# A change to a kernel

A Trainium2 kernel in raw Bass. Each change is traced through the code before it is run; then its result is given, and at the end why.

## The inputs

From the reference program:

~~~python
kernel_name = 'mk_seq_postln_d1_jaxref_r8_b9e803'
~~~

The reference program's inputs, by name, type and shape:

~~~text
L0_attn_input_embeds: bfloat16 [4, 1024, 128]
L0_attn_Wq: bfloat16 [1024, 128]
L0_attn_bq: bfloat16 [1024]
L0_attn_Wk: bfloat16 [1024, 128]
L0_attn_bk: bfloat16 [1024]
L0_attn_Wv: bfloat16 [1024, 128]
L0_attn_bv: bfloat16 [1024]
L0_attn_Wo: bfloat16 [128, 1024]
L0_attn_bo: bfloat16 [128]
L0_ffn_w12: float32 [8, 256, 128]
L0_ffn_w3: float32 [8, 128, 128]
L0_ffn_shared_w1: float32 [512, 128]
L0_ffn_shared_w2: float32 [512, 128]
L0_ffn_shared_w3: float32 [128, 512]
L0_ffn_router_w: float32 [8, 128]
L0_ffn_expert_bias: float32 [8]
~~~

## The kernel

This version passes the check below. Parts that the changes do not touch are left out, as marked.

~~~python
from contextlib import ExitStack
import numpy as np
import concourse.bass as bass
from concourse import mybir
F32 = mybir.dt.float32
F32R = mybir.dt.float32r
BF16 = mybir.dt.bfloat16
ALU = mybir.AluOpType
ACT = mybir.ActivationFunctionType
AX = mybir.AxisListType
P = 128
NB, S, D = 4, 1024, 128
NH, DH = 16, 64
PAIRS = NH // 2
NT = NB * S // P
KT = S // P
NE, FH = 8, 128
NSH = 4
NBLK = NE + NSH
GT = 4
NG = NT // GT
EPS = 1e-5
SCALE = DH ** -0.5
BODIES = NB * PAIRS // 2
LEAD = 12
# ... lines 26 to 34 stand in the diff
    if t % 2 == 0 and not last:
        at.update({0: ("q", 0), 2: ("q", 1), 4: ("k", 0), 6: ("k", 1)})
    if not (last and t == 3):
        at[10] = ("m", 0)
    if t % 2 == 0 and not (last and t == 2):
        at.update({12: ("v", 0), 14: ("v", 1)})
    return at
def is_static(x):
    return isinstance(x, int)
def build(nc, a, out):
    ctx = ExitStack()
    with ctx:
        def sb(name, shape, dt):
            return ctx.enter_context(nc.sbuf_tensor(name, shape, dt))
        def sem(name):
            return ctx.enter_context(nc.semaphore(name))
        ARENA = NT * NH * DH
        arena = sb("arena", [P, ARENA + NH * DH], BF16)
# ... lines 53 to 59 stand in the diff
        xtok = sb("xtok", [P, NT, D], BF16)
        wqkv = sb("wqkv", [P, 3, NH * DH], BF16)
        wq, wk, wv = (wqkv[:, k, :] for k in range(3))
        bq = sb("bq", [P, PAIRS], BF16)
        bk = sb("bk", [P, PAIRS], BF16)
        bqf = sb("bqf", [P, PAIRS], F32)
        bkf = sb("bkf", [P, PAIRS], F32)
        bv = sb("bv", [1, NH * DH], BF16)
        bo = sb("bo", [1, D], BF16)
        wo = sb("wo", [P, PAIRS, D], BF16)
        w3 = wqkv[:].rearrange("p a n -> p (a n)").bitcast(F32).rearrange("p (b d) -> p b d", b=NBLK)
        w_hi = sb("w_hi", [P, 2 * NBLK, FH], F32R)
        w_lo = sb("w_lo", [P, 2 * NBLK, FH], F32R)
        rw = sb("rw", [P, 3, NE], BF16)
        rw_rest = sb("rw_rest", [P, 2, NE], F32)
        ebias = sb("ebias", [P, NE], F32)
        earlier = sb("earlier", [P, NE, NE], F32)
        cos = sb("cos", [P, S], BF16)
# ... lines 78 to 84 stand in the diff
        qk_swap = sb("qk_swap", [P, 2, S], BF16)
        qk_cos = sb("qk_cos", [P, 2, S], BF16)
        qk_rope = sb("qk_rope", [P, 2, S], BF16)
        vt = sb("vt", [P, 2, KT, 2, DH + 1], BF16)
        prob = sb("prob", [P, PBUF, HALF], BF16)
        nmax = sb("nmax", [P, 2, KT], F32)
        nmax_hl = sb("nmax_hl", [P, 2, 2 * KT], BF16)
        nmax_t = sb("nmax_t", [2 * KT, P], BF16)
# ... lines 93 to 109 stand in the diff
            qk_rope[:].rearrange("p a s -> p (a s)").bitcast(F32)[:, NT * NE * k:NT * NE * (k + 1)]
            .rearrange("p (t e) -> p t e", t=NT) for k in range(4))
        above = aug_f[:, 0:NT * NE * NE].rearrange("p (t e f) -> p t e f", t=NT, e=NE)
        equal = aug_g[:, 0:NT * NE * NE].rearrange("p (t e f) -> p t e f", t=NT, e=NE)
        silu = prob[:].rearrange("p a s -> p (a s)").bitcast(F32)[:, 0:1024].rearrange("p (a s) -> p a s", a=2)
        acc = sb("acc", [P, 2, D], F32)
        pS = ctx.enter_context(nc.psum_tensor("pS", [P, 2, 512], F32))
        pY = ctx.enter_context(nc.psum_tensor("pY", [P, 2, 512], F32))
        ring = ctx.enter_context(nc.psum_tensor("ring", [P, 2, 1024], F32))
        odd = pY[:, 1, :]
        o_view = pY[:, 0, 0:4 * (DH + 1)].rearrange("p (q c) -> p q c", q=4)
        odd_m = pY[0:2 * KT, 1, 0:P // 2].bitcast(BF16)
# ... lines 122 to 124 left out
        ld_w = sem("ld_w")
# ... lines 126 to 143 left out
        mrow_in = sem("mrow_in")
        swap_in = sem("swap_in")
        aug_in = sem("aug_in")
        bias_done = sem("bias_done")
        cos_done = sem("cos_done")
        sin_done = sem("sin_done")
        rope_done = sem("rope_done")
# ... lines 151 to 166 stand in the diff
        x1t_b = sem("x1t_b")
        logit_full = sem("logit_full")
        eneg_done = sem("eneg_done")
        rt = sem("rt")
        h_full = sem("h_full")
        silu_done = sem("silu_done")
# ... lines 173 to 181 stand in the diff
        ZROW = DH + 2
        @block.sync
        def _(sp):
            sp.dma_start(wq, a["wqT"]).then_inc(ld_qk, 16)
            sp.dma_start(xT[:, 0:S], a["xT"][:, 0:S]).then_inc(ld_qk, 16)
            sp.dma_start(bq[:], a["bqT"]).then_inc(ld_qk, 16)
            sp.dma_start(bk[:], a["bkT"]).then_inc(ld_qk, 16)
            sp.dma_start(wk, a["wkT"]).then_inc(ld_qk, 16)
            sp.dma_start(cos[:], a["cos"]).then_inc(ld_rope, 16)
            sp.dma_start(sin[:], a["sin"]).then_inc(ld_rope, 16)
            def swap():
                for qk in range(2):
                    for r in range(4):
                        s = r ^ 1
                        sp.dma_start(qk_swap[32 * r:32 * r + 32, qk, :],
                                     qk_raw[32 * s:32 * s + 32, qk, :]).then_inc(swap_in, 16)
            def spread(par):
                for h in range(2):
                    sp.dma_start(q_aug[ROWS[h], par, h, :], qk_rope[ROWS[h], 0, :]).then_inc(aug_in, 16)
                    sp.dma_start(k_aug[ROWS[h], par, h, :], qk_rope[ROWS[h], 1, :]).then_inc(aug_in, 16)
                    sp.dma_start(q_aug[MROW[h]:MROW[h] + 2, par, h, :],
                                 k_aug[ZROW:ZROW + 2, par, 0, :]).then_inc(aug_in, 16)
            def maxima(par, h):
                for part in range(2):
                    sp.dma_start(q_aug[MROW[h] + part:MROW[h] + part + 1, par, h, :],
                                 nmax_t[KT * part:KT * part + KT, :]).then_inc(mrow_in, 16)
            sp.wait_ge(rope0, 2)
            swap()
            sp.dma_start(wv, a["wvT"]).then_inc(ld_v, 16)
            sp.dma_start(bv[:], a["bv"]).then_inc(ld_v, 16)
            sp.dma_start(ident[:], a["ident"]).then_inc(ld_id, 16)
            sp.wait_ge(aug_zero, 1)
            sp.wait_ge(rope0, 8)
            spread(0)
            sp.dma_start(xT[:, S:], a["xT"][:, S:]).then_inc(ld_qk, 16)
            sp.wait_ge(bias_done, 2)
            swap()
            sp.wait_ge(misc_done, PRO_EVACS)
            maxima(0, 0)
# ... lines 221 to 227 stand in the diff
            def body(j, last=False):
                evacs = j * BODY_EVACS + PRO_EVACS
                for t in range(4):
                    g = j * 4 + t
                    n = j * 2 + t // 2
                    order = sorted(odd_products(t, last).items())
                    if t % 2 == 0 and not (last and t == 2):
                        if not (is_static(j) and j == 0 and t == 0):
# ... lines 236 to 249 stand in the diff
            body(BODIES - 1, True)
            sp.wait_ge(misc_done, (BODIES - 1) * BODY_EVACS + PRO_EVACS + 5)
# ... lines 252 to 259 stand in the diff
                mm = pe.matmul(ring[:, r, half * 512:half * 512 + 512], q_aug[:, par, h, q * P:q * P + P],
                               k_aug[:, par, h, half * 512:half * 512 + 512], start=True, stop=True)
                if half:
                    mm.then_inc(score_full, 1)
            def qk_mm(kind, half, n_b, n_p):
                w = wq if kind == "q" else wk
                pe.matmul(odd, w[:, bass.ts(n_p, P)], xT[:, bass.ds(n_b * S + half * 512, 512)],
                          start=True, stop=True).then_inc(misc_full, 1)
            def v_mm(half, n_b, n_p):
                for k in range(4):
                    o = pY[:, 1, k * P:k * P + P]
                    pe.matmul(o, xT[:, bass.ds(n_b * S + half * 512 + k * P, P)], wv[:, bass.ts(n_p, P)],
                              start=True, stop=False, skip_group_check=True)
                    mm = pe.matmul(o, ones[:], bv[:, bass.ts(n_p, P)], start=False, stop=True,
                                   skip_group_check=True)
                mm.then_inc(misc_full, 1)
            def max_tr(head_par):
                pe.transpose(odd_m, nmax_hl[:, head_par, :], ident[:]).then_inc(misc_full, 1)
            def pv_mm(par, h, qh, kt):
                for q in range(4):
                    mm = pe.matmul(o_view[:, q, :], prob[:, kt, q * P:q * P + P], vt[:, par, kt, h, :],
                                   start=(kt == 0 and q == 0), stop=(kt == KT - 1), skip_group_check=True)
                mm.then_inc(pv_done, 1)
# ... lines 283 to 307 left out
            def body(j, last=False):
                evacs = j * BODY_EVACS + PRO_EVACS
                for t in range(4):
                    g = j * 4 + t
                    par, h = t // 2, t % 2
                    extra = odd_products(t, last)
                    for s in range(16):
                        qh, kt = s // 8, s % 8
                        e = g * 16 + s
                        begin = is_static(j) and j == 0 and t == 0
                        if s == 0:
                            pe.wait_ge(mrow_in, g * 32 + 32)
                        if not (begin and s < 2):
                            pe.wait_ge(exp_done, e - 1)
                        pe.matmul(pS[:, s % 2, :], k_aug[:, par, h, kt * P:kt * P + P],
                                  q_aug[:, par, h, qh * HALF:qh * HALF + HALF],
                                  start=True, stop=True).then_inc(st_full, 1)
                        m = 8 * t + s // 2 + LEAD
                        if not (last and m >= 32):
# ... lines 327 to 332 left out
                        if not (begin and qh == 0):
# ... lines 334 to 336 left out
                        for k in PV_AT.get(kt, ()):
                            if k == 0 and not (begin and qh == 0):
                                pe.wait_ge(norm_done, g * 2 + qh)
                            pv_mm(par, h, qh, k)
# ... lines 341 to 355 left out
                if last:
# ... lines 357 to 361 left out
            with pe.Fori(1, BODIES - 1) as j:
# ... lines 363 to 366 left out
            def b1_tr(T, r):
                for c in range(PAIRS):
                    mm = pe.matmul(ring[:, r, c * P:c * P + P], attn_t[:, T, c * P:c * P + P], ident[:],
                                   start=True, stop=True, skip_group_check=True)
                mm.then_inc(tr_full, 1)
            def b1_proj(T, r):
                for c in range(PAIRS):
                    pe.matmul(pY[:, r, 0:D], attn_tr[:, r, c * P:c * P + P], wo[:, c, :],
                              start=(c == 0), stop=False)
                pe.matmul(pY[:, r, 0:D], ones[:], bo[:], start=False, stop=True).then_inc(y_full, 1)
# ... lines 377 to 424 stand in the diff
                i = G * NBLK + c
                for k in range(2):
                    if not (first and c < 2):
                        pe.wait_ge((silu_done, hid_done)[k], i - 1)
                    b = 2 * c + k
                    for part in range(2):
                        mm = pe.matmul(H[c % 2][k], (w_hi, w_lo)[part][:, b, :], x1T[:, bass.ts(G, 512)],
                                       start=(part == 0), stop=(part == 1))
                mm.then_inc(h_full, 1)
            def ffn_down(G, c, gp, first):
                u, part = c // 3, c % 3
                if not (first and u == 0):
                    pe.wait_ge(ac, (G * GT + u - 1) * CHAIN + (4, 8, 9)[part])
                for b in range(4):
                    blk = part * 4 + b
                    o = Y[part][:, b * D:b * D + D] if part < 2 else Y[2][:, 0:D]
                    mm = pe.matmul(o, hid[:, gp, blk, u * P:u * P + P], w3[:, blk, :],
                                   start=(part < 2 or b == 0), stop=(part < 2 or b == 3),
                                   skip_group_check=True)
                mm.then_inc(yp_full, 1)
            def ffn_group(G, gp, first=False, second=False):
                for c in range(NBLK):
                    ffn_up(G, c, first)
                    if not first:
                        if c == 0:
                            pe.wait_ge(hid_done, G * NBLK)
                        ffn_down(G - 1, c, 1 - gp, second)
            ffn_group(0, 0, True)
            ffn_group(1, 1, False, True)
            with pe.Fori(1, NG // 2) as i:
                ffn_group(i * 2, 0)
                ffn_group(i * 2 + 1, 1)
            pe.wait_ge(hid_done, NG * NBLK)
            for c in range(NBLK):
                ffn_down(NG - 1, c, 1, False)
        @block.vector
        def _(dve):
            dve.memset(k_aug[:].rearrange("p a b s -> p (a b s)").bitcast(F32), 0.0).then_inc(memz, 1)
            dve.memset(q_aug[:].rearrange("p a b s -> p (a b s)").bitcast(F32), 0.0)
            dve.wait_ge(memz, 1)
            for h in range(2):
                ins = dve.memset(k_aug[MROW[h]:MROW[h] + 2, :, h, :], 1.0)
# ... lines 467 to 472 stand in the diff
            dve.tensor_copy(bkf[:], bk[:]).then_inc(bias_f, 1)
            dve.wait_ge(ld_rope, 32)
            dve.wait_ge(bias_f, 1)
            for k in range(2):
                dve.wait_ge(misc_done, 2 * k + 2)
                dve.tensor_scalar(qk_raw[:, k, :], qk_raw[:, k, :], (bqf, bkf)[k][:, 0:1], None,
                                  ALU.add).then_inc(rope0, 1)
            for k in range(2):
                dve.wait_ge(rope0, k + 1)
                dve.tensor_tensor(qk_cos[:, k, :], qk_raw[:, k, :], cos[:], ALU.mult).then_inc(rope0, 1)
            dve.wait_ge(swap_in, 128)
            for k in range(2):
                dve.tensor_tensor(qk_swap[:, k, :], qk_swap[:, k, :], sin[:], ALU.mult).then_inc(rope0, 1)
            for k in range(2):
                dve.wait_ge(rope0, 5 + k)
                dve.tensor_tensor(qk_rope[:, k, :], qk_cos[:, k, :], qk_swap[:, k, :], ALU.add).then_inc(rope0, 1)
            def row_max(r, hp, q, count):
                dve.wait_ge(score_full, count)
                dve.tensor_reduce(nmax[:, hp, q:q + 1], ring[:, r, :], AX.X, ALU.max,
                                  negate=True).then_inc(max_done, 1)
            def split_max(hp, head):
# ... lines 494 to 496 left out
                dve.tensor_tensor(nmax_hl[:, hp, KT:2 * KT], nmax[:, hp, :], nmax_hl[:, hp, 0:KT],
                                  ALU.subtract).then_inc(hl_done, 1)
            def normalise(half, at):
                dve.wait_ge(pv_done, half * 8 + 8)
                dve.reciprocal(recip[:], o_view[:, :, DH]).then_inc(rec_done, 1)
                dve.wait_ge(rec_done, half + 1)
                to = arena[:, bass.ds(at, 4 * NH * DH)].rearrange("p (q c) -> p q c", q=4)[:, :, 0:DH]
                dve.tensor_tensor(to, o_view[:, :, 0:DH], recip[:].unsqueeze(2).to_broadcast([P, 4, DH]),
                                  ALU.mult).then_inc(norm_done, 1)
            for m in range(LEAD):
                if m == KT:
                    split_max(0, 0)
                row_max(m % 2, m // 8, m % 8, m + 1)
            QROWS = 4 * NH * DH
# ... lines 511 to 530 stand in the diff
            with dve.Fori(1, BODIES - 1) as j:
                body(j)
            body(BODIES - 1, True)
            dve.wait_ge(ld_b, 96)
            dve.tensor_copy(rw[:, 0, :], raw_rw[:]).then_inc(r_split, 1)
            dve.wait_ge(r_split, 1)
            dve.tensor_tensor(rw_rest[:, 0, :], raw_rw[:], rw[:, 0, :], ALU.subtract).then_inc(r_split, 1)
            dve.wait_ge(r_split, 2)
            dve.tensor_copy(rw[:, 1, :], rw_rest[:, 0, :]).then_inc(r_split, 1)
            dve.wait_ge(r_split, 3)
            dve.tensor_tensor(rw_rest[:, 1, :], rw_rest[:, 0, :], rw[:, 1, :], ALU.subtract).then_inc(r_split, 1)
# ... lines 542 to 605 stand in the diff
                i = G * NBLK + c
# ... lines 607 to 659 stand in the diff
                if kind == "m":
                    act.activation(nmax_t[:], odd_m, ACT.Copy).then_inc(misc_done, 1)
                elif kind == "v":
                    act.activation(vt[:, par, 4 * half:4 * half + 4, :, 0:DH],
                                   odd.rearrange("p (k h c) -> p k h c", k=4, h=2),
                                   ACT.Copy).then_inc(misc_done, 1)
                else:
                    act.activation(qk_raw[:, 0 if kind == "q" else 1, half * 512:half * 512 + 512], odd,
                                   ACT.Copy).then_inc(misc_done, 1)
# ... lines 669 to 678 left out
            def body(j, last=False):
                evacs = j * BODY_EVACS + PRO_EVACS
                for t in range(4):
                    g = j * 4 + t
                    n = j * 2 + t // 2
                    extra = odd_products(t, last)
                    for s in range(16):
                        e = g * 16 + s
                        if not (is_static(j) and j == 0 and t == 0 and s < PBUF):
                            act.wait_ge(pv_done, e - PBUF + 1)
                        act.wait_ge(st_full, e + 1)
                        act.activation(prob[:, s % PBUF, :], pS[:, s % 2, :], ACT.Exp,
                                       scale=SCALE).then_inc(exp_done, 1)
                        if s in extra:
# ... lines 693 to 697 left out
                            if kind == "v" and half == 0 and not (is_static(j) and j == 0 and t == 0):
                                act.wait_ge(pv_done, g * 16)
                            if kind == "m":
                                act.wait_ge(mrow_in, g * 32 + 32)
                            act.wait_ge(misc_full, evacs)
                            evac(kind, half, (t // 2 + 1) % 2)
            body(0)
            with act.Fori(1, BODIES - 1) as j:
                body(j)
# ... lines 707 to 731 stand in the diff
                for c in range(NBLK):
                    i = G * NBLK + c
                    act.wait_ge(h_full, i + 1)
                    if not (first and c < 2):
                        act.wait_ge(hid_done, i - 1)
                    act.activation(silu[:, c % 2, :], H1[c % 2], ACT.Silu).then_inc(silu_done, 1)
            group(0, True)
            group(1)
# ... lines 740 to 747 stand in the diff
                col = n % PAIRS
                for k in range(2):
                    pool.tensor_tensor(qk_raw[:, k, :], qk_raw[:, k, :],
                                       (bq, bk)[k][:, bass.ds(col, 1)].to_broadcast([P, S]),
                                       ALU.add).then_inc(bias_done, 1)
                for k in range(2):
                    pool.wait_ge(bias_done, (n - 1) * 2 + 1 + k)
                    pool.tensor_tensor(qk_cos[:, k, :], qk_raw[:, k, :], cos[:], ALU.mult).then_inc(cos_done, 1)
                pool.wait_ge(swap_in, n * 128 + 128)
                for k in range(2):
                    pool.tensor_tensor(qk_swap[:, k, :], qk_swap[:, k, :], sin[:], ALU.mult).then_inc(sin_done, 1)
                if first:
# ... lines 760 to 762 left out
                for k in range(2):
                    pool.wait_ge(cos_done, (n - 1) * 2 + 1 + k)
                    pool.wait_ge(sin_done, (n - 1) * 2 + 1 + k)
                    pool.tensor_tensor(qk_rope[:, k, :], qk_cos[:, k, :], qk_swap[:, k, :],
                                       ALU.add).then_inc(rope_done, 1)
            pool.wait_ge(ld_rope, 32)
            pool.wait_ge(rope0, 8)
            pool.wait_ge(misc_done, PRO_EVACS - 1)
            rotate(1, True)
            with pool.Fori(2, NB * PAIRS) as n:
                pool.wait_ge(misc_done, (n - 2) * (BODY_EVACS // 2) + PRO_EVACS + 4)
# ... lines 774 to 782 stand in the diff
           L0_attn_Wo, L0_attn_bo, L0_ffn_w12, L0_ffn_w3, L0_ffn_shared_w1, L0_ffn_shared_w2,
           L0_ffn_shared_w3, L0_ffn_router_w, L0_ffn_expert_bias):
    import concourse.bacc as bacc
    from concourse.bass_utils import run_bass_kernel_spmd
    x = np.asarray(L0_attn_input_embeds).reshape(NB * S, D)
    bf16 = x.dtype
    freq = (1.0 / 10000.0 ** (np.arange(0, DH, 2, dtype=np.float32) / np.float32(DH))).astype(np.float32)
    angle = freq[:, None] * np.arange(S, dtype=np.float32)[None, :]
    cos, sin = np.cos(angle), np.sin(angle)
    w12 = np.asarray(L0_ffn_w12).reshape(2 * NE, FH, D)
    sw = np.stack([np.asarray(L0_ffn_shared_w1).reshape(NSH, FH, D),
                   np.asarray(L0_ffn_shared_w2).reshape(NSH, FH, D)], axis=1).reshape(2 * NSH, FH, D)
    sw3 = np.asarray(L0_ffn_shared_w3).reshape(D, NSH, FH).transpose(1, 0, 2)
    host = {
        "xT": x.T,
        "xtok": x.reshape(NT, P, D).transpose(1, 0, 2),
# ... lines 799 to 803 left out
        "bv": np.asarray(L0_attn_bv).reshape(1, NH * DH),
        "bo": np.asarray(L0_attn_bo).reshape(1, D),
        "woT": np.asarray(L0_attn_Wo).T.reshape(PAIRS, P, D).transpose(1, 0, 2),
        "w_upT": np.concatenate([w12, sw]).transpose(2, 0, 1),
        "w_downT": np.concatenate([np.asarray(L0_ffn_w3), sw3]).transpose(2, 0, 1),
        "rwT": np.asarray(L0_ffn_router_w).T,
        "ebias": np.broadcast_to(np.asarray(L0_ffn_expert_bias)[None, :], (P, NE)),
        "cos": np.concatenate([cos] * 4).astype(bf16),
        "sin": np.concatenate([-sin, sin] * 2).astype(bf16),
        "ident": np.eye(P, dtype=np.float32).astype(bf16),
        "earlier": np.broadcast_to(np.tril(np.ones((NE, NE), np.float32), -1), (P, NE, NE)),
# ... lines 815 to 821 left out
    out = nc.dram_tensor("out_dram", (NB * S, D), F32, kind="ExternalOutput").ap()
    build(nc, aps, out.rearrange("(t p) d -> p t d", p=P))
    r = run_bass_kernel_spmd(nc, [arrays], core_ids=[0])
    return r.results[0]["out_dram"].reshape(NB, S, D)
~~~

## The check

Each version is built for the chip and then run in the instruction-level simulator with its race detector on. The run must end, and the outputs must be finite and agree with the reference within bounds. A version can fail by a data race, a semaphore race, a deadlock, NaN or inf, wrong values, a read of memory that it has not written, or a refusal by the build. The simulator fills memory that was never written with NaN and refuses most reads of bytes that still belong to an earlier tile.

## Change 1, to the kernel above

~~~diff
--- before.py
+++ after.py
@@ -26,9 +26,9 @@
 PBUF = 8
 HALF = 512
 PRO_EVACS = 11
-CHAIN = NE + 4
+CHAIN = NE + 3
 BODY_EVACS = 16
-PV_AT = {4: (0, 1), 5: (2, 3), 6: (4,), 7: (5,)}
+PV_AT = {5: (0, 1), 6: (2, 3), 7: (4, 5)}
 PV_LATE = {0: (6,), 1: (7,)}
 def odd_products(t, last):
     at = {}
@@ -53,7 +53,7 @@
         attn_t = arena[:, 0:ARENA].rearrange("p (t c) -> p t c", t=NT)
         arena_f = arena[:, 0:ARENA].bitcast(F32)
         hid = arena_f[:, 0:2 * NBLK * 512].rearrange("p (g c t) -> p g c t", g=2, c=NBLK)
-        sum2 = arena_f[:, 2 * NBLK * 512:].rearrange("p (t d) -> p t d", t=NT)
+        sum2 = arena_f[:, 2 * NBLK * 512:2 * NBLK * 512 + 2 * GT * D].rearrange("p (g t d) -> p g t d", g=2, t=GT)
         raw_rw = sb("raw_rw", [P, NE], F32)
         xT = sb("xT", [P, NB * S], BF16)
         x1 = xT[:].rearrange("p (t d) -> p t d", t=NT)
@@ -78,7 +78,8 @@
         sin = sb("sin", [P, S], BF16)
         ident = sb("ident", [P, P], BF16)
         ones = sb("ones", [1, P], BF16)
-        eps = sb("eps", [P, 1], F32)
+        eps = sb("eps", [P, GT], F32)
+        power = sb("power", [P, GT], F32)
         q_aug = sb("q_aug", [P, 2, 2, S], BF16)
         k_aug = sb("k_aug", [P, 2, 2, S], BF16)
         qk_raw = sb("qk_raw", [P, 2, S], BF16)
@@ -93,17 +94,15 @@
         recip = sb("recip", [P, KT // 2], F32)
         aug_f = q_aug[:].rearrange("p a b s -> p (a b s)").bitcast(F32)
         aug_g = k_aug[:].rearrange("p a b s -> p (a b s)").bitcast(F32)
-        sum1 = sb("sum1", [P, NT, D], F32)
-        raw_w = sum1[:, 0:2 * NBLK, :]
+        raw_w = sb("raw_w", [P, 2 * NBLK, FH], F32)
+        sum1 = sb("sum1", [P, GT, D], F32)
         attn_tr = qk_raw
-        stat = sb("stat", [P, 2, 6], F32)
+        stat = sb("stat", [P, GT, 6], F32)
         spacer = sb("spacer", [P, 1], F32)
-        mv = sb("mv", [P, 2, 2], F32)
-        mv1 = sb("mv1", [P, NT, 2], F32)
-        mv2 = sb("mv2", [P, NT, 2], F32)
-        std = sb("std", [P, NT], F32)
-        rstd = sb("rstd", [P, NT], F32)
-        shift = sb("shift", [P, NT], F32)
+        mv = sb("mv", [P, GT, 2], F32)
+        var = sb("var", [P, GT], F32)
+        rstd = sb("rstd", [P, GT], F32)
+        shift = sb("shift", [P, GT], F32)
         x1T = sb("x1T", [P, NB * S], F32R)
         x1Tb = qk_cos[:].rearrange("p a s -> p (a s)")
         sig, sel, rank, gate = (
@@ -151,16 +150,15 @@
         rope0 = sem("rope0")
         w_split = sem("w_split")
         r_split = sem("r_split")
-        phase_b = sem("phase_b")
         tr_full = sem("tr_full")
         tr_done = sem("tr_done")
         y_full = sem("y_full")
         sum1_done = sem("sum1_done")
         stat_done = sem("stat_done")
         mv_done = sem("mv_done")
-        mvc_done = sem("mvc_done")
-        ln = sem("ln")
-        std_done = sem("std_done")
+        rstd_done = sem("rstd_done")
+        var_done = sem("var_done")
+        shift_done = sem("shift_done")
         x1_done = sem("x1_done")
         x1t_full = sem("x1t_full")
         x1t_r = sem("x1t_r")
@@ -173,9 +171,8 @@
         hid_done = sem("hid_done")
         yp_full = sem("yp_full")
         ac = sem("ac")
-        ln2 = sem("ln2")
         out_ready = sem("out_ready")
-        stored = sem("stored")
+        stored = [sem("stored_even"), sem("stored_odd")]
         block = ctx.enter_context(nc.Block())
         ROWS = [slice(0, DH), slice(DH, P)]
         MROW = [DH, 0]
@@ -221,7 +218,7 @@
             sp.dma_start(xtok[:], a["xtok"]).then_inc(ld_b, 16)
             sp.dma_start(bo[:], a["bo"]).then_inc(ld_b, 16)
             sp.dma_start(wo[:], a["woT"]).then_inc(ld_b, 16)
-            sp.dma_start(raw_w, a["w_upT"]).then_inc(ld_w, 16)
+            sp.dma_start(raw_w[:], a["w_upT"]).then_inc(ld_w, 16)
             sp.dma_start(raw_rw[:], a["rwT"]).then_inc(ld_b, 16)
             sp.dma_start(ebias[:], a["ebias"]).then_inc(ld_b, 16)
             sp.dma_start(earlier[:], a["earlier"]).then_inc(ld_b, 16)
@@ -236,14 +233,14 @@
                             sp.wait_ge(st_full, g * 16)
                         sp.wait_ge(rope_done, n * 2 + 2)
                         spread((t // 2 + 1) % 2)
-                    if t % 2 == 0 and not last:
-                        sp.wait_ge(bias_done, n * 2 + 4)
-                        swap()
                     for i, (_, (kind, _)) in enumerate(order):
                         if kind == "m":
                             sp.wait_ge(misc_done, evacs + i + 1)
                             maxima(((t + 1) % 4) // 2, (t + 1) % 2)
                     evacs = evacs + len(order)
+                    if t % 2 == 0 and not last:
+                        sp.wait_ge(bias_done, n * 2 + 4)
+                        swap()
             body(0)
             with sp.Fori(1, BODIES - 1) as j:
                 body(j)
@@ -252,8 +249,9 @@
             sp.dma_start(w3, a["w_downT"]).then_inc(ld_w3, 16)
             for g in range(NG):
                 sp.wait_ge(out_ready, g + 1)
-                sp.dma_start(out[:, g * GT:(g + 1) * GT, :], sum2[:, g * GT:(g + 1) * GT, :]).then_inc(stored, 16)
-            sp.wait_ge(stored, 16 * NG)
+                sp.dma_start(out[:, g * GT:(g + 1) * GT, :], sum2[:, g % 2, :, :]).then_inc(stored[g % 2], 16)
+            for par in range(2):
+                sp.wait_ge(stored[par], 16 * (NG // 2))
         @block.tensor
         def _(pe):
             def score_mm(r, par, h, q, half):
@@ -377,48 +375,55 @@
             pe.wait_ge(max_done, NB * NH * KT)
             pe.wait_ge(misc_done, (BODIES - 1) * BODY_EVACS + PRO_EVACS + 5)
             b1_tr(0, 0)
-            def b1_body(i, first, last):
-                for u in range(2):
-                    T = i * 2 + u
-                    if not (last and u == 1):
-                        if not (first and u == 0):
-                            pe.wait_ge(tr_done, T)
-                        b1_tr(T + 1, (u + 1) % 2)
-                    pe.wait_ge(tr_done, T + 1)
-                    if not first:
-                        pe.wait_ge(sum1_done, T - 1)
-                    b1_proj(T, u)
-            b1_body(0, True, False)
-            with pe.Fori(1, NT // 2 - 1) as i:
-                b1_body(i, False, False)
-            b1_body(NT // 2 - 1, False, True)
-            pe.wait_ge(r_split, 5)
-            pe.wait_ge(sum1_done, NT)
-            def x1_group(G):
+            def x1_tr():
                 for u in range(GT):
-                    if u == 0:
-                        pe.wait_ge(x1_done, G * GT + GT)
-                        if not is_static(G):
-                            pe.wait_ge(x1t_b, G)
-                            pe.wait_ge(x1t_r, G)
-                    mm = pe.matmul(ring[:, 0, u * P:u * P + P], x1[:, G * GT + u, :], ident[:],
+                    mm = pe.matmul(pS[:, 0, u * P:u * P + P], x1[:, x1_at[0] * GT + u, :], ident[:],
                                    start=True, stop=True, skip_group_check=True)
                 mm.then_inc(x1t_full, 1)
+            x1_at = [0]
+            def router(G):
                 pe.wait_ge(x1t_b, G + 1)
                 for u in range(GT):
                     for part in range(3):
-                        mm = pe.matmul(pY[:, 0, bass.ds((G * GT + u) * NE, NE)],
+                        mm = pe.matmul(pS[:, 1, bass.ds((G * GT + u) * NE, NE)],
                                        x1Tb[:, u * P:u * P + P], rw[:, part, :],
                                        start=(part == 0), stop=(part == 2), skip_group_check=True)
                 mm.then_inc(logit_full, 1)
-            x1_group(0)
-            with pe.Fori(1, NG) as G:
-                x1_group(G)
+            def b1_group(G, last=False):
+                begin = is_static(G) and G == 0
+                for u in range(GT):
+                    T = G * GT + u
+                    if not (last and u == GT - 1):
+                        if not (begin and u == 0):
+                            pe.wait_ge(tr_done, T)
+                        b1_tr(T + 1, (u + 1) % 2)
+                    if u == 0 and not (is_static(G) and G < 2):
+                        router(G - 2)
+                    if u == 2 and not begin:
+                        pe.wait_ge(x1_done, G)
+                        x1_at[0] = G - 1
+                        x1_tr()
+                    pe.wait_ge(tr_done, T + 1)
+                    if not (begin and u < 2):
+                        pe.wait_ge(sum1_done, T - 1)
+                    b1_proj(T, u % 2)
+            pe.wait_ge(r_split, 5)
+            b1_group(0)
+            b1_group(1)
+            with pe.Fori(2, NG - 1) as G:
+                b1_group(G)
+            b1_group(NG - 1, True)
+            router(NG - 2)
+            pe.wait_ge(x1_done, NG)
+            x1_at[0] = NG - 1
+            x1_tr()
+            router(NG - 1)
             pe.wait_ge(w_split, 2)
             pe.wait_ge(ld_w3, 16)
             pe.wait_ge(x1t_r, NG)
             pe.wait_ge(x1t_b, NG)
             pe.wait_ge(eneg_done, 1)
+            pe.wait_ge(sum1_done, NT)
             Y = [pY[:, 0, :], pY[:, 1, :], ring[:, 1, 512:1024]]
             H = [(pS[:, 0, :], pS[:, 1, :]), (ring[:, 0, 0:512], ring[:, 0, 512:1024])]
             def ffn_up(G, c, first):
@@ -467,6 +472,7 @@
             ins.then_inc(aug_zero, 1)
             dve.memset(ones[:], 1.0)
             dve.memset(eps[:], EPS)
+            dve.memset(power[:], -0.5)
             dve.memset(vt[:, :, :, :, DH:DH + 1], 1.0).then_inc(consts, 1)
             dve.wait_ge(ld_qk, 80)
             dve.tensor_copy(bqf[:], bq[:])
@@ -511,20 +517,25 @@
             def body(j, last=False):
                 here = j // 4 * (KT * NH * DH) + j % 4 * (4 * DH)
                 before = (j - 1) // 4 * (KT * NH * DH) + (j - 1) % 4 * (4 * DH)
-                if not is_static(j):
-                    here, before = dve.snap(here), dve.snap(before)
+                def ahead(x):
+                    return x if is_static(x) else dve.snap(x)
+                here, before = ahead(here), ahead(before)
                 for t in range(4):
                     g = j * 4 + t
                     for u in range(KT):
                         m = 8 * t + u + LEAD
+                        if u == 0 and not (is_static(j) and j == 0 and t == 0):
+                            at = ahead((here + (t - 1) * DH if t else before + 3 * DH) + QROWS)
+                        if u == 4:
+                            at = ahead(here + t * DH)
                         if not (last and m >= 32):
                             row_max(m % 2, (m // 8) % 2, m % 8, j * 32 + m + 1)
                         if u == 0 and not (is_static(j) and j == 0 and t == 0):
-                            normalise(g * 2 - 1, (here + (t - 1) * DH if t else before + 3 * DH) + QROWS)
+                            normalise(g * 2 - 1, at)
                         if u == 3 and not (last and t == 3):
                             split_max((t + 1) % 2, g + 1)
                         if u == 4:
-                            normalise(g * 2, here + t * DH)
+                            normalise(g * 2, at)
                 if last:
                     normalise(g * 2 + 1, here + 3 * DH + QROWS)
             body(0)
@@ -542,64 +553,47 @@
             dve.wait_ge(r_split, 4)
             dve.tensor_copy(rw[:, 2, :], rw_rest[:, 1, :]).then_inc(r_split, 1)
             dve.wait_ge(w_split, 2)
-            def b1(i, first):
-                for u in range(2):
-                    T = i * 2 + u
-                    dve.wait_ge(y_full, T + 1)
-                    dve.tensor_tensor(sum1[:, T, :], pY[:, u, 0:D], xtok[:, T, :], ALU.add).then_inc(sum1_done, 1)
-                    dve.wait_ge(sum1_done, T + 1)
-                    dve.memset(spacer[:], 0.0)
-                    dve.bn_stats(stat[:, u, :], sum1[:, T, :]).then_inc(stat_done, 1)
-                    dve.wait_ge(stat_done, T + 1)
-                    dve.memset(spacer[:], 0.0)
-                    dve.bn_aggr(mv[:, u, :], stat[:, u, :]).then_inc(mv_done, 1)
-                    dve.wait_ge(mv_done, T + 1)
-                    dve.tensor_scalar(mv1[:, T, :], mv[:, u, :], 1.0, None, ALU.mult).then_inc(mvc_done, 1)
-            b1(0, True)
-            with dve.Fori(1, NT // 2) as i:
-                b1(i, False)
-            dve.wait_ge(std_done, 1)
-            dve.reciprocal(rstd[:], std[:]).then_inc(ln, 1)
-            dve.wait_ge(ln, 1)
-            dve.wait_ge(mvc_done, NT)
-            dve.scalar_tensor_tensor(shift[:], mv1[:, :, 0], -1.0, rstd[:], ALU.mult, ALU.mult).then_inc(ln, 1)
-            dve.wait_ge(ln, 2)
-            dve.wait_ge(sum1_done, NT)
-            def x1_group(G):
+            def x1tb_evac(G):
+                dve.wait_ge(x1t_r, G + 1)
+                if not (is_static(G) and G == 0):
+                    dve.wait_ge(logit_full, G)
+                dve.tensor_copy(x1Tb[:, 0:512], pS[:, 0, :]).then_inc(x1t_b, 1)
+            def moments(count):
+                dve.wait_ge(stat_done, count * GT)
+                dve.memset(spacer[:], 0.0)
                 for u in range(GT):
-                    T = G * GT + u
-                    dve.tensor_scalar(x1[:, T, :], sum1[:, T, :], rstd[:, bass.ds(T, 1)],
-                                      shift[:, bass.ds(T, 1)], ALU.mult, ALU.add).then_inc(x1_done, 1)
-                dve.wait_ge(x1t_full, G + 1)
-                if not is_static(G):
-                    dve.wait_ge(logit_full, G)
-                dve.wait_ge(x1t_r, G + 1)
-                dve.tensor_copy(x1Tb[:, 0:512], ring[:, 0, 0:512]).then_inc(x1t_b, 1)
-            x1_group(0)
+                    ins = dve.bn_aggr(mv[:, u, :], stat[:, u, :])
+                ins.then_inc(mv_done, 1)
+            def shifts(count):
+                dve.wait_ge(rstd_done, count)
+                dve.scalar_tensor_tensor(shift[:], mv[:, :, 0], -1.0, rstd[:], ALU.mult,
+                                         ALU.mult).then_inc(shift_done, 1)
+                dve.wait_ge(shift_done, count)
+            def b1_stat(G, u):
+                dve.wait_ge(sum1_done, G * GT + u + 1)
+                dve.bn_stats(stat[:, u, :], sum1[:, u, :]).then_inc(stat_done, 1)
+            def b1_group(G):
+                if not (is_static(G) and G == 0):
+                    dve.wait_ge(x1_done, G)
+                for u in range(GT):
+                    dve.wait_ge(y_full, G * GT + u + 1)
+                    dve.tensor_tensor(sum1[:, u, :], pY[:, u % 2, 0:D], xtok[:, G * GT + u, :],
+                                      ALU.add).then_inc(sum1_done, 1)
+                    if u:
+                        b1_stat(G, u - 1)
+                b1_stat(G, GT - 1)
+                moments(G + 1)
+                if not (is_static(G) and G == 0):
+                    x1tb_evac(G - 1)
+                shifts(G + 1)
+                for u in range(GT):
+                    ins = dve.tensor_scalar(x1[:, G * GT + u, :], sum1[:, u, :], rstd[:, u:u + 1],
+                                            shift[:, u:u + 1], ALU.mult, ALU.add)
+                ins.then_inc(x1_done, 1)
+            b1_group(0)
             with dve.Fori(1, NG) as G:
-                x1_group(G)
-            dve.wait_ge(eneg_done, 1)
-            dve.tensor_scalar(rank, sig, 1.0, None, ALU.add).then_inc(rt, 1)
-            dve.wait_ge(rt, 1)
-            dve.reciprocal(sig, rank).then_inc(rt, 1)
-            dve.wait_ge(rt, 2)
-            dve.tensor_tensor(sel, sig, ebias[:].unsqueeze(1).to_broadcast([P, NT, NE]),
-                              ALU.add).then_inc(rt, 1)
-            dve.wait_ge(rt, 3)
-            mine = sel.unsqueeze(3).to_broadcast([P, NT, NE, NE])
-            other = sel.unsqueeze(2).to_broadcast([P, NT, NE, NE])
-            dve.tensor_tensor(above, other, mine, ALU.is_gt).then_inc(rt, 1)
-            dve.tensor_tensor(equal, other, mine, ALU.is_equal).then_inc(rt, 1)
-            dve.wait_ge(rt, 5)
-            dve.tensor_tensor(equal, equal, earlier[:].unsqueeze(1).to_broadcast([P, NT, NE, NE]),
-                              ALU.mult).then_inc(rt, 1)
-            dve.wait_ge(rt, 6)
-            dve.tensor_tensor(above, above, equal, ALU.add).then_inc(rt, 1)
-            dve.wait_ge(rt, 7)
-            dve.tensor_reduce(rank, above, AX.X, ALU.add).then_inc(rt, 1)
-            dve.wait_ge(rt, 8)
-            dve.scalar_tensor_tensor(gate, rank, 1.5, sig, ALU.is_lt, ALU.mult).then_inc(rt, 1)
-            dve.wait_ge(rt, 9)
+                b1_group(G)
+            x1tb_evac(NG - 1)
             Y = [pY[:, 0, :], pY[:, 1, :], ring[:, 1, 512:1024]]
             H2 = [pS[:, 1, :], ring[:, 0, 512:1024]]
             def up(G, c, gp):
@@ -607,53 +601,84 @@
                 dve.wait_ge(h_full, i + 1)
                 dve.wait_ge(silu_done, i + 1)
                 dve.tensor_tensor(hid[:, gp, c, :], silu[:, c % 2, :], H2[c % 2], ALU.mult).then_inc(hid_done, 1)
-            def down(G, c):
+            def down(G, c, gp, first):
                 u, part = c // 3, c % 3
                 T = G * GT + u
+                n = T * CHAIN
                 dve.wait_ge(yp_full, T * 3 + part + 1)
-                n = T * CHAIN + 4 * part
                 if part < 2:
                     for b in range(4):
                         e = part * 4 + b
-                        if e:
-                            dve.wait_ge(ac, n + b)
-                        src = x1[:, T, :] if e == 0 else acc[:, (e - 1) % 2, :]
-                        ins = dve.scalar_tensor_tensor(acc[:, e % 2, :], Y[part][:, b * D:b * D + D],
-                                                       gate[:, T, e:e + 1], src, ALU.mult, ALU.add)
+                        y, weight = Y[part][:, b * D:b * D + D], gate[:, T, e:e + 1]
+                        if e > 1:
+                            dve.wait_ge(ac, n + e - 1)
+                        if e == 1:
+                            ins = dve.tensor_scalar(acc[:, 1, :], y, weight, None, ALU.mult)
+                        else:
+                            ins = dve.scalar_tensor_tensor(acc[:, e % 2, :], y, weight,
+                                                           x1[:, T, :] if e == 0 else acc[:, e % 2, :],
+                                                           ALU.mult, ALU.add)
                         ins.then_inc(ac, 1)
                 else:
-                    dve.wait_ge(ac, n)
-                    dve.tensor_tensor(sum2[:, T, :], Y[2][:, 0:D], acc[:, 1, :], ALU.add).then_inc(ac, 1)
-                    dve.wait_ge(ac, n + 1)
-                    dve.memset(spacer[:], 0.0)
-                    dve.bn_stats(stat[:, 0, :], sum2[:, T, :]).then_inc(ac, 1)
-                    dve.wait_ge(ac, n + 2)
-                    dve.memset(spacer[:], 0.0)
-                    dve.bn_aggr(mv[:, 0, :], stat[:, 0, :]).then_inc(ac, 1)
-                    dve.wait_ge(ac, n + 3)
-                    dve.tensor_scalar(mv2[:, T, :], mv[:, 0, :], 1.0, None, ALU.mult).then_inc(ac, 1)
-            def group(G, gp, first=False):
+                    dve.wait_ge(ac, n + NE - 1)
+                    dve.tensor_tensor(acc[:, 0, :], Y[2][:, 0:D], acc[:, 0, :], ALU.add).then_inc(ac, 1)
+                    if u == 0 and not first:
+                        dve.wait_ge(stored[gp], G // 2 * 16)
+                    dve.wait_ge(ac, n + NE + 1)
+                    dve.tensor_tensor(sum2[:, gp, u, :], acc[:, 0, :], acc[:, 1, :], ALU.add).then_inc(ac, 1)
+                    dve.wait_ge(ac, n + NE + 2)
+                    dve.bn_stats(stat[:, u, :], sum2[:, gp, u, :]).then_inc(ac, 1)
+                    if u == GT - 1:
+                        dve.wait_ge(ac, n + CHAIN)
+                        dve.memset(spacer[:], 0.0)
+                        for v in range(GT):
+                            ins = dve.bn_aggr(mv[:, v, :], stat[:, v, :])
+                        ins.then_inc(mv_done, 1)
+            def finish(G, gp):
+                shifts(NG + G + 1)
+                for u in range(GT):
+                    ins = dve.tensor_scalar(sum2[:, gp, u, :], sum2[:, gp, u, :], rstd[:, u:u + 1],
+                                            shift[:, u:u + 1], ALU.mult, ALU.add)
+                ins.then_inc(out_ready, 1)
+            def group(G, gp, first=False, done=False):
                 for c in range(NBLK):
                     up(G, c, gp)
                     if not first:
-                        down(G - 1, c)
-            group(0, 0, True)
+                        down(G - 1, c, 1 - gp, is_static(G) and G < 3)
+                    if done and c == 1:
+                        finish(G - 2, gp)
+            mine = sel.unsqueeze(3).to_broadcast([P, NT, NE, NE])
+            other = sel.unsqueeze(2).to_broadcast([P, NT, NE, NE])
+            routing = [
+                lambda: dve.tensor_scalar(rank, sig, 1.0, None, ALU.add),
+                lambda: dve.reciprocal(sig, rank),
+                lambda: dve.tensor_tensor(sel, sig, ebias[:].unsqueeze(1).to_broadcast([P, NT, NE]), ALU.add),
+                lambda: dve.tensor_tensor(above, other, mine, ALU.is_gt),
+                lambda: dve.tensor_tensor(equal, other, mine, ALU.is_equal),
+                lambda: dve.tensor_tensor(equal, equal, earlier[:].unsqueeze(1).to_broadcast([P, NT, NE, NE]),
+                                          ALU.mult),
+                lambda: dve.tensor_tensor(above, above, equal, ALU.add),
+                lambda: dve.tensor_reduce(rank, above, AX.X, ALU.add),
+                lambda: dve.scalar_tensor_tensor(gate, rank, 1.5, sig, ALU.is_lt, ALU.mult),
+            ]
+            dve.wait_ge(eneg_done, 1)
+            for c in range(NBLK):
+                up(0, c, 0)
+                if c < len(routing):
+                    if c:
+                        dve.wait_ge(rt, c)
+                    routing[c]().then_inc(rt, 1)
+            dve.wait_ge(rt, len(routing))
             group(1, 1)
-            with dve.Fori(1, NG // 2) as i:
-                group(i * 2, 0)
-                group(i * 2 + 1, 1)
+            group(2, 0, done=True)
+            group(3, 1, done=True)
+            with dve.Fori(2, NG // 2) as i:
+                group(i * 2, 0, done=True)
+                group(i * 2 + 1, 1, done=True)
+            finish(NG - 2, 0)
             for c in range(NBLK):
-                down(NG - 1, c)
-            dve.wait_ge(std_done, 2)
-            dve.reciprocal(rstd[:], std[:]).then_inc(ln2, 1)
-            dve.wait_ge(ln2, 1)
-            dve.scalar_tensor_tensor(shift[:], mv2[:, :, 0], -1.0, rstd[:], ALU.mult, ALU.mult).then_inc(ln2, 1)
-            dve.wait_ge(ln2, 2)
-            for T in range(NT):
-                ins = dve.tensor_scalar(sum2[:, T, :], sum2[:, T, :], rstd[:, T:T + 1], shift[:, T:T + 1],
-                                        ALU.mult, ALU.add)
-                if T % GT == GT - 1:
-                    ins.then_inc(out_ready, 1)
+                down(NG - 1, c, 1, False)
+            finish(NG - 1, 1)
         @block.scalar
         def _(act):
             def evac(kind, half, par):
@@ -707,25 +732,24 @@
             body(BODIES - 1, True)
             act.wait_ge(cos_done, 2 * (NB * PAIRS - 1))
             act.wait_ge(swap_in, 128 * NB * PAIRS)
-            def b1(i, first):
-                for u in range(2):
-                    T = i * 2 + u
-                    act.wait_ge(tr_full, T + 1)
-                    if not first:
-                        act.wait_ge(y_full, T - 1)
-                    act.activation(attn_tr[:, u, :], ring[:, u, :], ACT.Copy).then_inc(tr_done, 1)
-            b1(0, True)
-            with act.Fori(1, NT // 2) as i:
-                b1(i, False)
-            act.wait_ge(mvc_done, NT)
-            act.activation(std[:], mv1[:, :, 1], ACT.Sqrt, bias=eps[:]).then_inc(std_done, 1)
-            def x1_group(G):
+            def x1t_evac(G):
                 act.wait_ge(x1t_full, G + 1)
-                act.activation(x1T[:, bass.ts(G, 512)], ring[:, 0, 0:512], ACT.Copy).then_inc(x1t_r, 1)
-            with act.Fori(0, NG) as G:
-                x1_group(G)
+                act.activation(x1T[:, bass.ts(G, 512)], pS[:, 0, :], ACT.Copy).then_inc(x1t_r, 1)
+            def b1_group(G):
+                for u in range(GT):
+                    act.wait_ge(tr_full, G * GT + u + 1)
+                    if not (is_static(G) and G == 0 and u < 2):
+                        act.wait_ge(y_full, G * GT + u - 1)
+                    act.activation(attn_tr[:, u % 2, :], ring[:, u % 2, :], ACT.Copy).then_inc(tr_done, 1)
+                    if u == 3 and not (is_static(G) and G == 0):
+                        x1t_evac(G - 1)
+            b1_group(0)
+            b1_group(1)
+            with act.Fori(2, NG) as G:
+                b1_group(G)
+            x1t_evac(NG - 1)
             act.wait_ge(logit_full, NG)
-            act.activation(sig.rearrange("p t e -> p (t e)"), pY[:, 0, 0:NT * NE], ACT.Exp,
+            act.activation(sig.rearrange("p t e -> p (t e)"), pS[:, 1, 0:NT * NE], ACT.Exp,
                            scale=-1.0).then_inc(eneg_done, 1)
             H1 = [pS[:, 0, :], ring[:, 0, 0:512]]
             def group(G, first=False):
@@ -740,8 +764,6 @@
             with act.Fori(1, NG // 2) as i:
                 group(i * 2)
                 group(i * 2 + 1)
-            act.wait_ge(ac, NT * CHAIN)
-            act.activation(std[:], mv2[:, :, 1], ACT.Sqrt, bias=eps[:]).then_inc(std_done, 1)
         @block.gpsimd
         def _(pool):
             def rotate(n, first):
@@ -774,9 +796,14 @@
                 pool.wait_ge(rope_done, (n - 2) * 2 + 2)
                 rotate(n, False)
             pool.wait_ge(ld_w, 16)
-            pool.tensor_copy(w_hi[:], raw_w).then_inc(w_split, 1)
+            pool.tensor_copy(w_hi[:], raw_w[:]).then_inc(w_split, 1)
             pool.wait_ge(w_split, 1)
-            pool.tensor_tensor(w_lo[:], raw_w, w_hi[:].bitcast(F32), ALU.subtract).then_inc(w_split, 1)
+            pool.tensor_tensor(w_lo[:], raw_w[:], w_hi[:].bitcast(F32), ALU.subtract).then_inc(w_split, 1)
+            with pool.Fori(0, 2 * NG) as G:
+                pool.wait_ge(mv_done, G + 1)
+                pool.tensor_tensor(var[:], mv[:, :, 1], eps[:], ALU.add).then_inc(var_done, 1)
+                pool.wait_ge(var_done, G + 1)
+                pool.tensor_tensor(rstd[:], var[:], power[:], ALU.pow).then_inc(rstd_done, 1)
 _IN = ["xT", "xtok", "wqT", "wkT", "wvT", "bqT", "bkT", "bv", "bo", "woT", "w_upT", "w_downT", "rwT",
        "ebias", "cos", "sin", "ident", "earlier"]
 def kernel(L0_attn_input_embeds, L0_attn_Wq, L0_attn_bq, L0_attn_Wk, L0_attn_bk, L0_attn_Wv, L0_attn_bv,
~~~

### Trace

1. The hunks in order.
- `CHAIN` 12→11; `PV_AT` moves PV products later.
- `sum2` becomes [P,2,GT,D] in the arena; `eps` widens, `power` is new.
- `raw_w` gets its own buffer; `sum1`, `stat`, `mv`, `rstd`, `shift` shrink or widen to GT; `var` replaces `std`.
- Semaphores: `rstd_done`, `var_done`, `shift_done` and a pair `stored` come; `phase_b`, `mvc_done`, `ln`, `std_done`, `ln2` go.
- SP: `swap()` moves after `maxima`; stores use two slots.
- PE: `b1_group` interleaves projection, x1 transposes (pS bank 0) and router (pS bank 1).
- DVE: snapped offsets, grouped layernorm, routing inside the first up pass, a new `down`/`finish`.
- ACT: no Sqrt; x1 evacuation inside b1. Pool: `rstd` by `pow`.

2. Does late PV outrun exp, or starve it? PE at step e waits `exp_done` ≥ e-1. At kt=5 (e=5) 4 exps are done and k=0,1 are read; at kt=6, 5 are done for k=2,3; at kt=7, 6 are done for k=4,5. The late k=6,7 see 7 and 8 at e=8,9. ACT's exp 8 wants `pv_done` ≥ 1, issued at step 5; exp 13 wants 6, issued at step 7, while PE first wants `exp_done` 14 at step 15. No cycle. The o_view wait `norm_done >= g*2+qh` at s=13 needs DVE's u=4, whose score is issued at s=8–9. Consistent.

3. Can the moved swap starve its consumers? For t=0 the m evacuation is entry 4, so SP waits `evacs+5`; pool's bias needs only +4 there. Swap, rope, then spread at t=2 feeds scores from t=2, s=8. The m product at t=0, s=10 depends only on the t=0 spread, which precedes it on SP. `qk_swap` reuse: `bias_done` n*2+4 comes after pool waited for the older `rope_done`. Closed by `pool.wait_ge(rope_done, (n - 2) * 2 + 2)`.

4. Space: the old `sum1` took 16384 bytes per partition; `raw_w` 24·128·4 = 12288 plus `sum1` 2048 is 14336. It shrinks. `sum2` ends at float 12288+1024 = 13312 of 16384. In bounds.

5. Snapped `at`: for j=0, t=0, u=0 it is neither set nor used; at u=4 it is set before `normalise(g*2, at)`. At later t, u=0 it gives here+(t-1)*DH+QROWS, as before. Values unchanged.

6. PE b1, ring and pY. `b1_tr(T+1)` waits `tr_done` T, so the copy of T-1, same slot, is finished. `b1_proj(T)` waits `sum1_done` T-1, so T-2 has left its pY bank. T=0,1 lack that wait; `pe.wait_ge(r_split, 5)` follows the last `normalise` on DVE, and `misc_done` covers ACT's reads of bank 1. ACT's copy T waits `y_full` T-1, freeing `attn_tr`.

7. Does the interleaving deadlock? Group 1: PE at u=2 waits `x1_done` 1, from DVE group 0, which needs only four y_full, mv and pool. Then `x1_tr` gives `x1t_full` 1; ACT evacuates after its u=3 copy (needs `y_full` 6, projections u=0,1, with u=1 issued before). DVE group 1 takes four y_full, then `x1tb_evac(0)` with `x1t_r` 1 and `logit_full` 0. PE group 2, u=0: router(0) waits `x1t_b` 1, and all group 1 projections are already issued. Middle G=4: router(2) wants `x1t_b` 3, from DVE group 3 whose `logit_full` 2 comes from router(1) in PE group 3. End: group 7 does router(5) and x1_tr(6), then router(6), `x1_done` 8, x1_tr(7), router(7); DVE's final `x1tb_evac(7)` wants `x1t_r` 8 and `logit_full` 7. Every count is reachable.

8. pS bank 0: x1_tr in group g overwrites what ACT and DVE read. Router(g-2) earlier in that group waited `x1t_b` g-1, and DVE waited `x1t_r` before reading, so neither reader overlaps PE or the other; the Trainium skill makes even read against read on one bank × quadrant a collision. Bank 1 has no reader before `logit_full` 8. Router groups run one after another, so a later start clearing the bank's bits does not harm finished sums. `ffn_up` follows `eneg_done`, `x1t_r`, `x1t_b`, and `sum1_done` NT.

9. Statistics: `moments(G+1)` waits 4(G+1) of `stat_done`; four incs per group match. Pool reads `mv[:, :, 1]` [P,4] with `eps` [P,4], waits `var_done`, then `pow`. Are `mv` and `rstd` overwritten early? The next `mv_done` follows the DVE wait on `rstd_done`, and the next pool write of `rstd` waits a `mv_done` issued after the tensor_scalars on DVE's FIFO. Operands are all SBUF, so the GpSimd ban on PSUM is met. The Trainium skill does not say whether `pow` is a legal tensor_tensor operation there; it remains a residual build risk. `power` is memset at DVE's start, before any mv.

10. Removed spacers: `bn_stats` now follows its semaphore wait directly, or after another op. The Trainium skill says a same-engine read needs a semaphore or an intervening op; `wait_ge(sum1_done, G*GT+u+1)` and `wait_ge(ac, n+NE+2)` supply it.

11. `ac` count: e=0..7 give 8, Y2 add 9, sum2 add 10, bn_stats 11 = CHAIN. e=2 waits n+1 and reads acc 0; e=7 waits n+6, where e=5 wrote acc 1. The Y2 add waits n+7 (e=6); the sum2 add waits n+9, covering e=7; bn_stats waits n+10. PE's (4,8,9) match: Y2 is read by increment 9.

12. `finish`: group 2 does finish(0) with `rstd_done` 9, mv from down(0) at the end of group 1. Group 7 does finish(5), then finish(6), down(7), finish(7). down(7)'s aggregation overwrites mv only after shifts for 6. Slots: down(2) waits `stored[0]` 16 at u=0, with group 0's store issued after finish(0) at c=1 of group 2; down(3) waits `stored[1]` 3//2·16 = 16; down(7) waits 48 = groups 1, 3, 5. One store per parity is in flight, so partial increments cannot mix.

13. Routing: step c waits rt c; all nine precede the first `gate` read by `wait_ge(rt, 9)`. `hid` and `sum2` over `attn_t` are written only after PE's transposes. The hid slot reuse stays behind `yp_full`.

14. Forecast: no fault found. The riskiest new access is pS bank 0 shared by PE, ACT and DVE, closed by `pe.wait_ge(x1t_b, G + 1)` in `router` before the next `x1_tr`. What remains is the build's view of `pow` on GpSimd and of the register expressions. A pass is expected.

Verdict before the run: it passes the check (chance of passing: 82 in 100).

### Result

The version passed the check.

## Why change 1 passed

A near version failed with a semaphore race:

~~~text
SemaphoreRace: SP (I-253) increments semaphore 154:stored from 16 to 32 and is not ordered after DVE (I-4850)'s wait for it >= 16, which can be met by SP (I-251) (incremented it to 16) and also by this update: on hardware the wait may pass after either.
~~~

From that version to this one:

~~~diff
--- before.py
+++ after.py
@@ -173,5 +173,5 @@
         ac = sem("ac")
         out_ready = sem("out_ready")
-        stored = sem("stored")
+        stored = [sem("stored_even"), sem("stored_odd")]
         block = ctx.enter_context(nc.Block())
         ROWS = [slice(0, DH), slice(DH, P)]
@@ -250,6 +250,7 @@
             for g in range(NG):
                 sp.wait_ge(out_ready, g + 1)
-                sp.dma_start(out[:, g * GT:(g + 1) * GT, :], sum2[:, g % 2, :, :]).then_inc(stored, 16)
-            sp.wait_ge(stored, 16 * NG)
+                sp.dma_start(out[:, g * GT:(g + 1) * GT, :], sum2[:, g % 2, :, :]).then_inc(stored[g % 2], 16)
+            for par in range(2):
+                sp.wait_ge(stored[par], 16 * (NG // 2))
         @block.tensor
         def _(pe):
@@ -623,5 +624,5 @@
                     dve.tensor_tensor(acc[:, 0, :], Y[2][:, 0:D], acc[:, 0, :], ALU.add).then_inc(ac, 1)
                     if u == 0 and not first:
-                        dve.wait_ge(stored, (G - 1) * 16)
+                        dve.wait_ge(stored[gp], G // 2 * 16)
                     dve.wait_ge(ac, n + NE + 1)
                     dve.tensor_tensor(sum2[:, gp, u, :], acc[:, 0, :], acc[:, 1, :], ALU.add).then_inc(ac, 1)
~~~

The easiest place to break is the reuse of `sum2`, now two slots, stored to DRAM while DVE refills them. `dve.wait_ge(stored[gp], G // 2 * 16)` on the pair `stored = [sem("stored_even"), sem("stored_odd")]` keeps it right.

The near version had one `stored` and `dve.wait_ge(stored, (G - 1) * 16)`. Before DVE reaches the wait for 16 in `down(2)`, `finish(1)` has already raised `out_ready`, so SP may issue the store of group 1. That store takes the same semaphore from 16 to 32, and its increments can help meet the wait meant for the store of group 0. The message names SP (I-253), SP (I-251) and DVE (I-4850) accordingly.

The rule comes from the message and from the Trainium skill's page on DMA: two DMAs in flight sharing one semaphore can fill a count before the first has landed, and a semaphore of its own for each in-flight slot cures it.

With one semaphore per parity, the store of group 2 is issued only after `finish(2)`, which follows the wait on `stored[0]` in `down(2)`. SP ends on 16 * (8 // 2) = 64 per parity.

The trace in hindsight. The forecast was right. Step 12 decided it: "One store per parity is in flight, so partial increments cannot mix"; its waits of 16, 16 and 48 recount correctly.

Step 3 is false where it says the t=0 m product "depends only on the t=0 spread". That product is the maxima of scores 8 to 15 and goes to `maxima(0, 1)`, parity 0, while `spread((t // 2 + 1) % 2)` at t=0 fills parity 1. Parity 0 came from `spread(0)` in the prologue, or from the previous body's t=2. The step's conclusion stands.

The build doubts of steps 9 and 14, `pow` on GpSimd and the register expressions, are settled by the pass for build and simulator; a chip is not run. Step 14 ranked pS bank 0 riskiest; the near run points to `stored`.

To carry over. When a full output buffer is cut to two alternating slots with DMA stores on one semaphore, check whether a wait counts the earlier store alone while the next slot's store is ordered neither after that wait nor after the earlier store's increments; if so, the wait can be met by either store, and a semaphore of its own for each slot, or adding one of those orders, cures it.
